# DLRM forward pass: embedding lookup, pairwise dot products, three-layer MLP

A Trainium2 kernel in raw Bass, and a series of changes to it. Each change is traced through the code, then its result is given.

The kernel runs a batch in tiles of 128 samples. GpSimd gathers the rows of the large tables by indirect DMA; the `PICKED` smallest tables are instead looked up by one-hot matmuls over a high and a low fp32r part of each table, with the one-hot rows built on VectorE and ScalarE. TensorE transposes the gathered rows into PSUM, the copies land in `ET`, and matmuls over groups of four samples give the pairwise products, which go through `gram` and DRAM into `zT` for three MLP layers. All five engines have hand-written streams inside one block, and explicit semaphores order the hand-overs, among them dependencies between two instructions of one engine such as the `Abs` and the `Relu` of `make_last_hot`. Most staging buffers have two slots, chosen by `k % 2`, `t % 2`, `m % 2` or `n % 2`.

## The kernel

This version passes the check below.

~~~python
import concourse.bass as bass
from concourse import mybir
from contextlib import ExitStack
def dlrm_tower(nc, dense_rows, ids, picked_ids, gathered_tables, picked_tables,
               w1_chunks, b1_cols, w2, b2_cols, w3_cols, out):
    fp32 = mybir.dt.float32
    fp32r = mybir.dt.float32r
    i32 = mybir.dt.int32
    ALU = mybir.AluOpType
    ACT = mybir.ActivationFunctionType
    P = 128
    B, FG = ids.shape
    FP = picked_ids.shape[0]
    F = FG + FP
    D = gathered_tables[0].shape[1]
    T = B // P
    S = 4
    G = P // S
    Q = 32
    QUADS = [list(range(f, min(f + 4, FG))) for f in range(0, FG, 4)]
    NQ = len(QUADS)
    GB = 4
    GU = 2 * GB
    U = G // GU
    J = F - 1
    W = (J - TAIL) // 2
    DN = dense_rows.shape[0]
    BLOCK_ROWS = [W * W, W * W, W * W, J * TAIL]
    ROWS = BLOCK_ROWS[:3] + [BLOCK_ROWS[3] + DN]
    NC = len(ROWS)
    N1 = w2.shape[0] // P
    N2 = w2.shape[1] // P
    ORDER = [0, 2, 1, 3]
    V = 125
    CH = [t.shape[0] // V for t in picked_tables]
    CM = max(CH)
    ctx = ExitStack()
    with ctx:
        def sb(name, shape, dt=fp32):
            return ctx.enter_context(nc.sbuf_tensor(name, shape, dt))
        def pb(name, shape, dt=fp32):
            return ctx.enter_context(nc.psum_tensor(name, shape, dt))
        def sem(name):
            return ctx.enter_context(nc.semaphore(name))
        ids_sb = sb("ids_sb", [P, T, FG], i32)
        pick_ids = sb("pick_ids", [V, 2, B], i32)
        row_int = sb("row_int", [V, 2, CM], i32)
        row_no = sb("row_no", [V, 2, CM])
        table = sb("table", [V, 2, CM, D])
        parts = sb("parts", [V, 2, 2, CM, D], fp32r)
        hot = sb("hot", [V, 2, CM, B], fp32r)
        ident = sb("ident", [P, P])
        rows = sb("rows", [P, 2, FG, D])
        ET = sb("ET", [P, T, G, S, Q])
        gram = sb("gram", [P, 2, J, G])
        zT = sb("zT", [P, T, NC, P])
        w1_sb = sb("w1_sb", [P, NC, N1 * P])
        w2_sb = sb("w2_sb", [P, N1, N2 * P])
        w3_sb = sb("w3_sb", [P, N2])
        b1_sb = sb("b1_sb", [P, N1])
        b2_sb = sb("b2_sb", [P, N2])
        h1 = sb("h1", [P, N1, P])
        h2 = sb("h2", [P, N2, P])
        y_sb = sb("y_sb", [1, B])
        psT = pb("psT", [P, 2, 4, P])
        psG = pb("psG", [P, 2, 2, 512])
        psH = pb("psH", [P, 2, 4, P])
        psY = psH[0:1, 0, 3, :]
        def h1_psum(t, n):
            return psG[:, n // 2, n % 2, 0:P] if t == T - 1 else psH[:, n // 2, n % 2, :]
        psP = psG[:, :, 0, :]
        blocks = nc.dram_tensor("pair_blocks", (T, 2, P, W * G), fp32, kind="Internal").ap()
        tail = nc.dram_tensor("pair_tail", (T, P, TAIL * G), fp32, kind="Internal").ap()
        ids_in = sem("ids_in")
        ident_zero = sem("ident_zero")
        ident_ready = sem("ident_ready")
        pad_zero = sem("pad_zero")
        gram_zero = sem("gram_zero")
        w1_in = sem("w1_in")
        w2_in = sem("w2_in")
        small_in = sem("small_in")
        dense_in = sem("dense_in")
        gathered = [[sem(f"gathered_{t}_{q}") for q in range(NQ)] for t in range(T)]
        pick_ids_in = [sem(f"pick_ids_in_{k}") for k in range(FP)]
        row_int_ready = sem("row_int_ready")
        row_no_ready = sem("row_no_ready")
        table_in = [sem(f"table_in_{k}") for k in range(FP)]
        distance_ready = sem("distance_ready")
        last_hot_ready = sem("last_hot_ready")
        hot_ready = sem("hot_ready")
        high_ready = sem("high_ready")
        low_ready = sem("low_ready")
        filled = sem("filled")
        picked = sem("picked")
        picked_out = sem("picked_out")
        et_dve = sem("et_dve")
        et_act = sem("et_act")
        multiplied = sem("multiplied")
        gram_dve = sem("gram_dve")
        gram_act = sem("gram_act")
        blocks_out = [sem(f"blocks_out_{t}") for t in range(T)]
        tail_out = [sem(f"tail_out_{t}") for t in range(T)]
        chunk_in = [[sem(f"chunk_in_{t}_{c}") for c in range(NC)] for t in range(T)]
        l1_done = sem("l1_done")
        l2_done = sem("l2_done")
        l3_done = sem("l3_done")
        h1_dve = sem("h1_dve")
        h1_act = sem("h1_act")
        h2_dve = sem("h2_dve")
        h2_act = sem("h2_act")
        y_ready = sem("y_ready")
        out_done = sem("out_done")
        def row_number(k, c):
            return row_no[:, int(CH[k] != min(CH)), c:c + 1]
        BY_DVE = [n >= NQ and n % 2 == 0 for n in range(T * NQ)]
        def wait_copied(eng, n):
            if sum(BY_DVE[:n]):
                eng.wait_ge(et_dve, sum(BY_DVE[:n]))
            if n - sum(BY_DVE[:n]):
                eng.wait_ge(et_act, n - sum(BY_DVE[:n]))
        def quad_views(n):
            fs = QUADS[n % NQ]
            return (ET[:, n // NQ, :, :, fs[0]:fs[-1] + 1],
                    psT[:, n % 2, 0:len(fs), :].rearrange("d f (s g) -> d g s f", s=S))
        def unit_views(m, s):
            t, u = divmod(m, U)
            src = psG[Q * s:Q * s + J, m % 2, :, 0:GB * S * J].rearrange(
                "i b (g c) -> i b g c", c=S * J)[:, :, :, J * s:J * (s + 1)]
            dst = gram[Q * s:Q * s + J, t % 2, :, GU * u:GU * (u + 1)].rearrange("i j (b g) -> i b g j", g=GB)
            return dst, src
        steps = []
        for t in range(T):
            for u in range(U):
                steps.append(("unit", U * t + u))
                if t < T - 1 and u >= 1:
                    steps.append(("quad", NQ * (t + 1) + u - 1))
            if t < T - 1:
                rest = [("quad", NQ * (t + 1) + q) for q in range(U - 1, NQ)]
                layers = [("layer1", t - 1), ("layer2", t - 1), ("layer3", t - 1)] if t >= 1 else []
                for x in range(max(len(rest), len(layers))):
                    steps += layers[x:x + 1] + rest[x:x + 1]
        steps += [("layer1", T - 2), ("layer2", T - 2), ("chunk", 0), ("chunk", 1), ("layer3", T - 2),
                  ("chunk", 2), ("chunk", 3), ("relu1", T - 1), ("layer2", T - 1), ("layer3", T - 1)]
        block = ctx.enter_context(nc.Block())
        @block.sync
        def _(sp):
            sp.dma_start(ids_sb[:, :, :], ids.rearrange("(t p) f -> p t f", p=P)).then_inc(ids_in, 16)
            for k in range(FP):
                if k >= 2:
                    sp.wait_ge(hot_ready, sum(CH[:k - 1]) - (k - 1))
                    sp.wait_ge(last_hot_ready, k - 1)
                if k >= 1:
                    sp.dma_start(pick_ids[:, k % 2, :], picked_ids[k].partition_broadcast(V)).then_inc(pick_ids_in[k], 16)
                if k >= 2:
                    sp.wait_ge(low_ready, k - 1)
                sp.dma_start(table[:, k % 2, 0:CH[k], :],
                             picked_tables[k].rearrange("(p c) d -> p c d", c=CH[k])).then_inc(table_in[k], 16)
            sp.dma_start(w1_sb[:, :, :], w1_chunks).then_inc(w1_in, 16)
            sp.dma_start(zT[BLOCK_ROWS[3]:ROWS[3], :, 3, :],
                         dense_rows.rearrange("k (t p) -> k t p", p=P)).then_inc(dense_in, 16)
            sp.dma_start(w2_sb[:, :, :], w2.rearrange("(k p) n -> p k n", p=P)).then_inc(w2_in, 16)
            sp.dma_start(b1_sb[:, :], b1_cols).then_inc(small_in, 16)
            sp.dma_start(b2_sb[:, :], b2_cols).then_inc(small_in, 16)
            sp.dma_start(w3_sb[:, :], w3_cols).then_inc(small_in, 16)
            def read_rows(t, c, block, i0, ni, w):
                src = block.rearrange("(s i) (j g) -> s i j g", s=S, g=G)[:, i0:i0 + ni, :, :].rearrange(
                    "s i j g -> (i j) s g")
                sp.dma_start(zT[0:ni * w, t, c, :].rearrange("r (s g) -> r s g", s=S), src
                             ).then_inc(chunk_in[t][c], 16)
            for t in range(T):
                sp.wait_ge(gram_dve, U * (t + 1))
                sp.wait_ge(gram_act, U * (t + 1))
                sp.dma_start(blocks[t].rearrange("b p c -> p b c"),
                             gram[:, t % 2, 0:2 * W, :].rearrange("p (b j) g -> p b (j g)", b=2)
                             ).then_inc(blocks_out[t], 16)
                sp.dma_start(tail[t], gram[:, t % 2, 2 * W:J, :].rearrange("p j g -> p (j g)")
                             ).then_inc(tail_out[t], 16)
                sp.wait_ge(blocks_out[t], 16)
                read_rows(t, 0, blocks[t, 0], 0, W, W)
                read_rows(t, 1, blocks[t, 1], 0, W, W)
                read_rows(t, 2, blocks[t, 1], W, W, W)
                sp.wait_ge(tail_out[t], 16)
                read_rows(t, 3, tail[t], 0, J, TAIL)
            sp.wait_ge(y_ready, T)
            sp.dma_start(out.rearrange("b o -> o b"), y_sb[:, :]).then_inc(out_done, 16)
            sp.wait_ge(out_done, 16)
        @block.gpsimd
        def _(pool):
            pool.memset(ident[:, :], 0.0).then_inc(ident_zero, 1)
            pool.wait_ge(ident_zero, 1)
            pool.affine_select(out=ident[:, :], in_=ident[:, :], compare_op=ALU.not_equal, fill=1.0, base=0,
                               pattern=[[-1, P]], channel_multiplier=1).then_inc(ident_ready, 1)
            pool.iota(row_int[:, 0, :], pattern=[[1, CM]], base=0, channel_multiplier=min(CH)).then_inc(row_int_ready, 1)
            pool.iota(row_int[:, 1, :], pattern=[[1, CM]], base=0, channel_multiplier=max(CH)).then_inc(row_int_ready, 1)
            pool.wait_ge(ids_in, 16)
            for t in range(T):
                if t >= 2:
                    pool.wait_ge(filled, NQ * (t - 1))
                for q in range(NQ):
                    for f in QUADS[q]:
                        pool.indirect_dma_start(
                            out=rows[:, t % 2, f, :], out_offset=None, in_=gathered_tables[f],
                            in_offset=bass.IndirectOffsetOnAxis(ap=ids_sb[:, t, f:f + 1], axis=0),
                        ).then_inc(gathered[t][q], 16)
        @block.tensor
        def _(pe):
            def transposes(n):
                t, q = divmod(n, NQ)
                pe.wait_ge(gathered[t][q], 16 * len(QUADS[q]))
                if n >= 2:
                    wait_copied(pe, n - 1)
                for x, f in enumerate(QUADS[q]):
                    last = pe.transpose(psT[:, n % 2, x, :], rows[:, t % 2, f, :], ident[:, :])
                last.then_inc(filled, 1)
            def pick(k):
                if k >= 2:
                    pe.wait_ge(picked_out, k - 1)
                for x, ready in enumerate((high_ready, low_ready)):
                    pe.wait_ge(ready, k + 1)
                    for c in range(CH[k]):
                        if x == 0:
                            if c < CH[k] - 1:
                                pe.wait_ge(hot_ready, sum(CH[:k]) - k + c + 1)
                            else:
                                pe.wait_ge(last_hot_ready, k + 1)
                        last = pe.matmul(psP[:, k % 2, :], parts[:, k % 2, x, c, :], hot[:, k % 2, c, :],
                                         start=x == 0 and c == 0, stop=x == 1 and c == CH[k] - 1)
                last.then_inc(picked, 1)
            def product_unit(m):
                t, u = divmod(m, U)
                if u == 0:
                    wait_copied(pe, NQ * (t + 1))
                if m == 0:
                    pe.wait_ge(picked_out, FP)
                if m >= 2:
                    pe.wait_ge(gram_dve, m - 1)
                    pe.wait_ge(gram_act, m - 1)
                for x in range(GU):
                    group = ET[:, t, GU * u + x, :, :]
                    stationary = group.rearrange("d s f -> d (s f)")[:, 0:Q * (S - 1) + J]
                    o = psG[0:Q * (S - 1) + J, m % 2, x // GB, S * J * (x % GB):S * J * (x % GB + 1)]
                    last = pe.matmul(o, stationary, group[:, :, 1:F], start=True, stop=True)
                last.then_inc(multiplied, 1)
            def layer1(t):
                for c in range(NC):
                    pe.wait_ge(chunk_in[t][c], 16)
                if t == 0:
                    pe.wait_ge(w1_in, 16)
                    pe.wait_ge(dense_in, 16)
                else:
                    pe.wait_ge(y_ready, t)
                    pe.wait_ge(h2_act, t)
                for n in range(N1):
                    for c in range(NC):
                        last = pe.matmul(psH[:, n // 2, n % 2, :], w1_sb[0:ROWS[c], c, P * n:P * (n + 1)],
                                         zT[0:ROWS[c], t, c, :], start=c == 0, stop=c == NC - 1)
                    if n % 2 == 1:
                        last.then_inc(l1_done, 1)
            def last_layer1(c):
                if c == 0:
                    pe.wait_ge(gram_dve, U * T)
                    pe.wait_ge(gram_act, U * T)
                pe.wait_ge(chunk_in[T - 1][c], 16)
                for n in ORDER:
                    last = pe.matmul(psG[:, n // 2, n % 2, 0:P], w1_sb[0:ROWS[c], c, P * n:P * (n + 1)],
                                     zT[0:ROWS[c], T - 1, c, :], start=c == 0, stop=c == NC - 1)
                    if c == NC - 1:
                        last.then_inc(l1_done, 1)
            def layer2(t):
                if t == 0:
                    pe.wait_ge(w2_in, 16)
                if t < T - 1:
                    pe.wait_ge(h1_dve, 2 * (t + 1))
                    pe.wait_ge(h1_act, 2 * (t + 1))
                for k in ORDER:
                    pe.wait_ge(h1_dve if k < 2 else h1_act, 2 * t + 1 + k % 2)
                    for n in range(N2):
                        last = pe.matmul(psH[:, n, 2, :], w2_sb[:, k, P * n:P * (n + 1)], h1[:, k, :],
                                         start=k == ORDER[0], stop=k == ORDER[-1])
                        if k == ORDER[-1]:
                            last.then_inc(l2_done, 1)
            def layer3(t):
                if t == 0:
                    pe.wait_ge(small_in, 48)
                pe.wait_ge(h2_dve, t + 1)
                pe.wait_ge(h2_act, t + 1)
                for k in range(N2):
                    last = pe.matmul(psY, w3_sb[:, k:k + 1], h2[:, k, :], start=k == 0, stop=k == N2 - 1)
                last.then_inc(l3_done, 1)
            pe.wait_ge(ident_ready, 1)
            for x in range(max(FP, NQ)):
                if x < FP:
                    pick(x)
                if x < NQ:
                    transposes(x)
            pe.wait_ge(pad_zero, T)
            for step, x in steps:
                if step == "unit":
                    product_unit(x)
                elif step == "quad":
                    transposes(x)
                elif step == "layer1":
                    layer1(x)
                elif step == "layer2":
                    layer2(x)
                elif step == "layer3":
                    layer3(x)
                elif step == "chunk":
                    last_layer1(x)
        @block.vector
        def _(dve):
            def quad_copy(n):
                if BY_DVE[n]:
                    dve.wait_ge(filled, n + 1)
                    dve.tensor_copy(*quad_views(n)).then_inc(et_dve, 1)
            def make_hot(k):
                dve.wait_ge(pick_ids_in[k], 16)
                if k >= 2:
                    dve.wait_ge(picked, k - 1)
                for c in range(CH[k] - 1):
                    dve.tensor_scalar(hot[:, k % 2, c, :], pick_ids[:, k % 2, :], row_number(k, c), None, ALU.is_equal
                                      ).then_inc(hot_ready, 1)
            def split_low(k):
                dve.wait_ge(high_ready, k + 1)
                dve.tensor_tensor(parts[:, k % 2, 1, 0:CH[k], :], table[:, k % 2, 0:CH[k], :],
                                  parts[:, k % 2, 0, 0:CH[k], :], ALU.subtract).then_inc(low_ready, 1)
            def unit_copies(m):
                if m // U >= 2:
                    dve.wait_ge(blocks_out[m // U - 2], 16)
                    dve.wait_ge(tail_out[m // U - 2], 16)
                dve.wait_ge(multiplied, m + 1)
                dve.tensor_copy(*unit_views(m, 0))
                dve.tensor_copy(*unit_views(m, 1)).then_inc(gram_dve, 1)
            def relu1(t):
                for n in range(2):
                    dve.wait_ge(l1_done, 2 * t + 1 + (2 * n if t == T - 1 else 0))
                    dve.tensor_scalar(h1[:, n, :], h1_psum(t, n), b1_sb[:, n:n + 1], 0.0, ALU.add, ALU.max
                                      ).then_inc(h1_dve, 1)
            def relu2(t):
                dve.wait_ge(l2_done, N2 * t + 1)
                dve.tensor_scalar(h2[:, 0, :], psH[:, 0, 2, :], b2_sb[:, 0:1], 0.0, ALU.add, ALU.max
                                  ).then_inc(h2_dve, 1)
            def take_y(t):
                dve.wait_ge(l3_done, t + 1)
                dve.tensor_copy(y_sb[:, P * t:P * (t + 1)], psY).then_inc(y_ready, 1)
            dve.memset(gram[:, :, :, :].rearrange("p b j g -> p (b j g)"), 0.0).then_inc(gram_zero, 1)
            dve.wait_ge(row_int_ready, 2)
            dve.tensor_copy(row_no[:, :, :], row_int[:, :, :]).then_inc(row_no_ready, 1)
            dve.wait_ge(row_no_ready, 1)
            for k in range(FP):
                make_hot(k)
                split_low(k)
            dve.wait_ge(small_in, 48)
            for step, x in steps:
                if step == "unit":
                    unit_copies(x)
                elif step == "quad":
                    quad_copy(x)
                elif step in ("layer1", "relu1"):
                    relu1(x)
                elif step == "layer2":
                    relu2(x)
                elif step == "layer3":
                    take_y(x)
        @block.scalar
        def _(act):
            def quad_copy(n):
                if not BY_DVE[n]:
                    act.wait_ge(filled, n + 1)
                    act.copy(*quad_views(n)).then_inc(et_act, 1)
            def pick_copy(k):
                act.wait_ge(picked, k + 1)
                act.copy(ET[:, :, :, :, FG + k], psP[:, k % 2, :].rearrange("d (t s g) -> d t g s", t=T, s=S)
                         ).then_inc(picked_out, 1)
            def split_high(k):
                act.wait_ge(table_in[k], 16)
                if k >= 2:
                    act.wait_ge(picked, k - 1)
                act.copy(parts[:, k % 2, 0, 0:CH[k], :], table[:, k % 2, 0:CH[k], :]).then_inc(high_ready, 1)
            def make_last_hot(k):
                columns = hot[:, k % 2, CH[k] - 1, :]
                act.wait_ge(pick_ids_in[k], 16)
                act.activation(columns, pick_ids[:, k % 2, :], ACT.Abs, bias=row_number(k, CH[k] - 1),
                               scale=-1.0).then_inc(distance_ready, 1)
                act.wait_ge(distance_ready, k + 1)
                act.activation(columns, columns, ACT.Relu, bias=1.0, scale=-1.0
                               ).then_inc(last_hot_ready, 1)
            def zero_pads(t):
                act.wait_ge(gram_zero, 1)
                act.copy(ET[:, t, :, :, F:Q].rearrange("d g s f -> d (g s) f"),
                         gram[:, 0, 0:S * (Q - F), :].rearrange("d f g -> d (f g)").rearrange(
                             "d (x f) -> d x f", f=Q - F)).then_inc(pad_zero, 1)
            def unit_copies(m):
                if m // U >= 2:
                    act.wait_ge(blocks_out[m // U - 2], 16)
                    act.wait_ge(tail_out[m // U - 2], 16)
                act.wait_ge(multiplied, m + 1)
                act.copy(*unit_views(m, 2))
                act.copy(*unit_views(m, 3)).then_inc(gram_act, 1)
            def relu1(t):
                for n in range(2, 4):
                    act.wait_ge(l1_done, 2 * t + 2 + (2 * (n - 2) if t == T - 1 else 0))
                    act.activation(h1[:, n, :], h1_psum(t, n), ACT.Relu, bias=b1_sb[:, n:n + 1]).then_inc(h1_act, 1)
            def relu2(t):
                act.wait_ge(l2_done, N2 * (t + 1))
                act.activation(h2[:, 1, :], psH[:, 1, 2, :], ACT.Relu, bias=b2_sb[:, 1:2]).then_inc(h2_act, 1)
            act.dma_start(pick_ids[:, 0, :], picked_ids[0].partition_broadcast(V)).then_inc(pick_ids_in[0], 16)
            act.wait_ge(row_no_ready, 1)
            split_high(0)
            make_last_hot(0)
            for x in range(max(FP, NQ)):
                if x + 1 < FP:
                    split_high(x + 1)
                    make_last_hot(x + 1)
                if x < FP:
                    pick_copy(x)
                if x < NQ:
                    quad_copy(x)
                if x < T:
                    zero_pads(x)
            act.wait_ge(small_in, 48)
            act.wait_ge(gram_zero, 1)
            for step, x in steps:
                if step == "unit":
                    unit_copies(x)
                elif step == "quad":
                    quad_copy(x)
                elif step in ("layer1", "relu1"):
                    relu1(x)
                elif step == "layer2":
                    relu2(x)
def feature_order(sizes, picked):
    by_size = sorted(range(len(sizes)), key=lambda f: (-sizes[f], f))
    gather, pick = by_size[:-picked], by_size[-picked:]
    return gather, pick[::-1]
def chunk_rows(features, n_dense):
    n = len(features)
    w = (n - 1 - TAIL) // 2
    def pair(i, j):
        a, b = sorted((features[i], features[j]))
        return a * n - a * (a + 1) // 2 + b - a - 1 if i < j else -1
    chunks = [[pair(i, j) for i in range(w) for j in range(1, w + 1)],
              [pair(i, j) for i in range(w) for j in range(w + 1, 2 * w + 1)],
              [pair(i, j) for i in range(w, 2 * w) for j in range(w + 1, 2 * w + 1)],
              [pair(i, j) for i in range(n - 1) for j in range(n - TAIL, n)]]
    chunks[3] += [n * (n - 1) // 2 + x for x in range(n_dense)]
    return [c + [-1] * (128 - len(c)) for c in chunks]
PICKED = 8
TAIL = 4
def kernel(**inputs):
    import numpy as np
    import concourse.bacc as bacc
    from concourse.bass_utils import run_bass_kernel_spmd
    def columns(v):
        return np.ascontiguousarray(np.asarray(v).reshape(-1, 128).T)
    ids = np.asarray(inputs["ids"])
    n_dense = inputs["dense_ctx"].shape[1]
    gather, pick = feature_order([inputs[f"tbl_{f}"].shape[0] for f in range(ids.shape[1])], PICKED)
    w1 = np.asarray(inputs["W_top1"])
    w1_chunks = np.zeros((128, 4, w1.shape[1]), w1.dtype)
    for c, chunk in enumerate(chunk_rows(gather + pick, n_dense)):
        for p, row in enumerate(chunk):
            if row >= 0:
                w1_chunks[p, c] = w1[row]
    arrays = {
        "in_dense": np.ascontiguousarray(np.asarray(inputs["dense_ctx"]).T),
        "in_ids": np.ascontiguousarray(ids[:, gather]),
        "in_picked_ids": np.ascontiguousarray(ids[:, pick].T),
        "in_w1": w1_chunks,
        "in_b1": columns(inputs["b_top1"]),
        "in_w2": np.ascontiguousarray(inputs["W_top2"]),
        "in_b2": columns(inputs["b_top2"]),
        "in_w3": columns(inputs["W_top3"]),
    }
    for f in gather + pick:
        arrays[f"in_tbl_{f}"] = np.ascontiguousarray(inputs[f"tbl_{f}"])
    nc = bacc.Bacc("TRN2", target_bir_lowering=False, num_devices=1)
    aps = {name: nc.dram_tensor(name, a.shape, mybir.dt.from_np(a.dtype), kind="ExternalInput").ap()
           for name, a in arrays.items()}
    out = nc.dram_tensor("out_y", (ids.shape[0], 1), mybir.dt.float32, kind="ExternalOutput").ap()
    dlrm_tower(nc, aps["in_dense"], aps["in_ids"], aps["in_picked_ids"],
               [aps[f"in_tbl_{f}"] for f in gather], [aps[f"in_tbl_{f}"] for f in pick],
               aps["in_w1"], aps["in_b1"], aps["in_w2"], aps["in_b2"], aps["in_w3"], out)
    r = run_bass_kernel_spmd(nc, [arrays], core_ids=[0])
    return r.results[0]["out_y"]
~~~

## The check

Each version is built for the chip and then run in the instruction-level simulator with its race detector on. The run must end, and the outputs must be finite and agree with the reference within bounds. A version can fail by a data race (a PSUM bank conflict among them), a semaphore race, a deadlock, NaN or inf, wrong values, a read of memory that it has not written, or a refusal by the build. The simulator fills memory that was never written with NaN and refuses most reads of bytes that still belong to an earlier tile.

## Change 1, to the kernel above

~~~diff
--- before.py
+++ after.py
@@ -48,6 +48,7 @@
         row_no = sb("row_no", [V, 2, CM])
         table = sb("table", [V, 2, CM, D])
         parts = sb("parts", [V, 2, 2, CM, D], fp32r)
+        distance = sb("distance", [V, B])
         hot = sb("hot", [V, 2, CM, B], fp32r)
         ident = sb("ident", [P, P])
         rows = sb("rows", [P, 2, FG, D])
@@ -378,12 +379,11 @@
                     act.wait_ge(picked, k - 1)
                 act.copy(parts[:, k % 2, 0, 0:CH[k], :], table[:, k % 2, 0:CH[k], :]).then_inc(high_ready, 1)
             def make_last_hot(k):
-                columns = hot[:, k % 2, CH[k] - 1, :]
                 act.wait_ge(pick_ids_in[k], 16)
-                act.activation(columns, pick_ids[:, k % 2, :], ACT.Abs, bias=row_number(k, CH[k] - 1),
+                act.activation(distance[:, :], pick_ids[:, k % 2, :], ACT.Abs, bias=row_number(k, CH[k] - 1),
                                scale=-1.0).then_inc(distance_ready, 1)
                 act.wait_ge(distance_ready, k + 1)
-                act.activation(columns, columns, ACT.Relu, bias=1.0, scale=-1.0
+                act.activation(hot[:, k % 2, CH[k] - 1, :], distance[:, :], ACT.Relu, bias=1.0, scale=-1.0
                                ).then_inc(last_hot_ready, 1)
             def zero_pads(t):
                 act.wait_ge(gram_zero, 1)
~~~

The change adds an SBUF buffer `distance` and has `make_last_hot` write the `Abs` result there instead of in place in `hot`, so that `Relu` reads `distance` and writes `hot`. Two things are to be checked: whether all buffers, `distance` included, fit in an SBUF partition, and whether `Relu` for one table has read `distance` before `Abs` for the next table overwrites it.

`psP[:, k % 2, :]` is 512 columns wide and takes a matmul over `hot`, so B is 512 and `distance` takes 2,048 bytes on a partition. The buffers that scale with `CM` cost 7,184 bytes per chunk and all others under 129,000 bytes even at F = Q. Eleven chunks plus `distance` therefore fit the 208 KiB that the Trainium skill (SBUF) calls usable. The table sizes are not printed; with `CM` up to eleven, space is not the fault.

`distance` has one slot, where `columns` alternated between halves of `hot` by `k % 2`. ACT runs `make_last_hot(0)`, then `split_high(1)` and `make_last_hot(1)`. Before the `Abs` of table 1 stand waits on `table_in[1]` and `pick_ids_in[1]`, two DMAs that SP issues without waiting on ACT; the `picked` wait begins at k = 2. `distance_ready` >= 1 covers nothing after the `Abs` of table 0, and ACT never waits on `last_hot_ready`. The second `Abs` thus writes `distance` unordered against the first `Relu`'s read.

Program order on ScalarE alone does not satisfy the detector, which asks for a semaphore between the two.

Verdict: it fails with a data race.

Result: the version failed with a data race.

~~~text
RaceCondition: Single-core race (core 0)
WRITE(distance) without proper synchronization with prior op READ(distance) which is Activation instruction #4, but this WRITE is only synchronized with Activation instructions through #3.
Prior Instruction I-1271 : ACT Activation wait:S[distance_ready]>=1 out=[dt.float32r@hot_set+3584:[[10240, 125], [1, 512]]] in=[dt.float32@distance_set:[[512, 125], [1, 512]], 1, -1, 0] func=ActivationFunctionType.Relu  update:S[last_hot_ready]++1
Current Instruction I-1275 : ACT Activation wait:S[pick_ids_in_1]>=16 out=[dt.float32@distance_set:[[512, 125], [1, 512]]] in=[dt.int32@pick_ids_set+512:[[1024, 125], [1, 512]], dt.float32@row_no_set+7:[[20, 125], [1, 1]], -1, 0] func=ActivationFunctionType.Abs  update:S[distance_ready]++1
~~~

## Change 2, to the kernel above

~~~diff
--- before.py
+++ after.py
@@ -445,7 +445,7 @@
               [pair(i, j) for i in range(n - 1) for j in range(n - TAIL, n)]]
     chunks[3] += [n * (n - 1) // 2 + x for x in range(n_dense)]
     return [c + [-1] * (128 - len(c)) for c in chunks]
-PICKED = 8
+PICKED = 7
 TAIL = 4
 def kernel(**inputs):
     import numpy as np
~~~

The change lowers `PICKED` from 8 to 7, so that one more table is gathered by indirect DMA and one fewer is picked by the one-hot matmul. Two things are to be checked: whether `row_number` still yields the right rows for every `CH` of the remaining picked tables, and whether the waits on `gathered`, `filled` and `picked_out` match the new `QUADS` and `FP`.

`table` holds row p * CH[k] + c at partition p, chunk c. `row_int` numbers its slot 0 with `channel_multiplier=min(CH)` and slot 1 with `max(CH)`, and `row_number` takes slot 0 when `CH[k]` equals `min(CH)`. This is right exactly when every `CH` is the minimum or the maximum, which the passing kernel's eight tables already need. `pick` is the tail of `by_size`, so 7 drops the largest of the eight. The minimum stays; each of the others equals the minimum or the old maximum. If one still has the old maximum, slot 1 is unchanged; if none does, all equal the minimum and use slot 0.

Each gather adds 16 to `gathered[t][q]`, and `transposes` waits for `16 * len(QUADS[q])` on that quad's own semaphore. `filled` rises once per quad, and GpSimd reuses `rows[:, t % 2]` after `NQ * (t - 1)`. `pick_copy` raises `picked_out` seven times, and unit 0 waits for `FP` = 7. The ramp runs `max(FP, NQ)` >= 7 turns, so all four `zero_pads` are still issued. `chunk_rows(gather + pick, n_dense)` rebuilds the weight rows in the new feature order.

Verdict: it passes the check.

Result: the version passed the check.

## Change 3, on top of change 2

~~~diff
--- before.py
+++ after.py
@@ -48,6 +48,7 @@
         row_no = sb("row_no", [V, 2, CM])
         table = sb("table", [V, 2, CM, D])
         parts = sb("parts", [V, 2, 2, CM, D], fp32r)
+        distance = sb("distance", [V, B])
         hot = sb("hot", [V, 2, CM, B], fp32r)
         ident = sb("ident", [P, P])
         rows = sb("rows", [P, 2, FG, D])
@@ -378,12 +379,11 @@
                     act.wait_ge(picked, k - 1)
                 act.copy(parts[:, k % 2, 0, 0:CH[k], :], table[:, k % 2, 0:CH[k], :]).then_inc(high_ready, 1)
             def make_last_hot(k):
-                columns = hot[:, k % 2, CH[k] - 1, :]
                 act.wait_ge(pick_ids_in[k], 16)
-                act.activation(columns, pick_ids[:, k % 2, :], ACT.Abs, bias=row_number(k, CH[k] - 1),
+                act.activation(distance[:, :], pick_ids[:, k % 2, :], ACT.Abs, bias=row_number(k, CH[k] - 1),
                                scale=-1.0).then_inc(distance_ready, 1)
                 act.wait_ge(distance_ready, k + 1)
-                act.activation(columns, columns, ACT.Relu, bias=1.0, scale=-1.0
+                act.activation(hot[:, k % 2, CH[k] - 1, :], distance[:, :], ACT.Relu, bias=1.0, scale=-1.0
                                ).then_inc(last_hot_ready, 1)
             def zero_pads(t):
                 act.wait_ge(gram_zero, 1)
~~~

The change adds a buffer `distance` of shape `[V, B]`, which takes the `Abs` result in `make_last_hot` and feeds the `Relu` that writes `hot`. Two things are to be checked: whether `distance` is free of pending reads when the next `make_last_hot` writes it, and whether the SBUF allocations with `distance` added stay within a partition.

`make_last_hot(k)` writes `distance` with `Abs`, waits for `distance_ready` >= k + 1, and reads `distance` with `Relu`, which raises `last_hot_ready`. There is one `distance` for all seven tables. ACT issues `make_last_hot(0)`, then at x = 0 the copy of `split_high(1)` and the `Abs` of table 1.

The waits in between are `table_in[1]` and `pick_ids_in[1]`. SP issues both DMAs with its `k >= 2` waits skipped, so neither shows that ACT's `Relu` is done. The `picked` wait in `split_high` also starts at k = 2. Only PE and SP wait on `last_hot_ready`, while ACT has, of its own work, seen just `distance_ready` = 1, the end of the first `Abs`. The write of `distance` for table 1 races with the read by the `Relu` of table 0. Program order on ScalarE is not enough for the detector, which demands a semaphore.

As for space, `distance` takes 512 * 4 = 2,048 bytes. Buffers scaling with `CM` cost 7,184 bytes per chunk and the rest under 130,000 at F = Q, so up to eleven chunks, a count that the code does not print, fit 208 KiB.

Verdict: it fails with a data race.

Result: the version failed with a data race.

~~~text
RaceCondition: Single-core race (core 0)
WRITE(distance) without proper synchronization with prior op READ(distance) which is Activation instruction #4, but this WRITE is only synchronized with Activation instructions through #3.
Prior Instruction I-1236 : ACT Activation wait:S[distance_ready]>=1 out=[dt.float32r@hot_set+3584:[[10240, 125], [1, 512]]] in=[dt.float32@distance_set:[[512, 125], [1, 512]], 1, -1, 0] func=ActivationFunctionType.Relu  update:S[last_hot_ready]++1
Current Instruction I-1240 : ACT Activation wait:S[pick_ids_in_1]>=16 out=[dt.float32@distance_set:[[512, 125], [1, 512]]] in=[dt.int32@pick_ids_set+512:[[1024, 125], [1, 512]], dt.float32@row_no_set+7:[[20, 125], [1, 1]], -1, 0] func=ActivationFunctionType.Abs  update:S[distance_ready]++1
~~~

## Change 4, on top of change 2

~~~diff
--- before.py
+++ after.py
@@ -17,6 +17,7 @@
     S = 4
     G = P // S
     Q = 32
+    PAD = Q - F
     QUADS = [list(range(f, min(f + 4, FG))) for f in range(0, FG, 4)]
     NQ = len(QUADS)
     GB = 4
@@ -48,10 +49,11 @@
         row_no = sb("row_no", [V, 2, CM])
         table = sb("table", [V, 2, CM, D])
         parts = sb("parts", [V, 2, 2, CM, D], fp32r)
+        distance = sb("distance", [V, B])
         hot = sb("hot", [V, 2, CM, B], fp32r)
         ident = sb("ident", [P, P])
         rows = sb("rows", [P, 2, FG, D])
-        ET = sb("ET", [P, T, G, S, Q])
+        ET = sb("ET", [P, T, G * S * F + PAD])
         gram = sb("gram", [P, 2, J, G])
         zT = sb("zT", [P, T, NC, P])
         w1_sb = sb("w1_sb", [P, NC, N1 * P])
@@ -112,6 +114,7 @@
         out_done = sem("out_done")
         def row_number(k, c):
             return row_no[:, int(CH[k] != min(CH)), c:c + 1]
+        embeddings = ET[:, :, 0:G * S * F].rearrange("d t (g s f) -> d t g s f", s=S, f=F)
         BY_DVE = [n >= NQ and n % 2 == 0 for n in range(T * NQ)]
         def wait_copied(eng, n):
             if sum(BY_DVE[:n]):
@@ -120,7 +123,7 @@
                 eng.wait_ge(et_act, n - sum(BY_DVE[:n]))
         def quad_views(n):
             fs = QUADS[n % NQ]
-            return (ET[:, n // NQ, :, :, fs[0]:fs[-1] + 1],
+            return (embeddings[:, n // NQ, :, :, fs[0]:fs[-1] + 1],
                     psT[:, n % 2, 0:len(fs), :].rearrange("d f (s g) -> d g s f", s=S))
         def unit_views(m, s):
             t, u = divmod(m, U)
@@ -236,9 +239,10 @@
                     pe.wait_ge(gram_dve, m - 1)
                     pe.wait_ge(gram_act, m - 1)
                 for x in range(GU):
-                    group = ET[:, t, GU * u + x, :, :]
-                    stationary = group.rearrange("d s f -> d (s f)")[:, 0:Q * (S - 1) + J]
-                    o = psG[0:Q * (S - 1) + J, m % 2, x // GB, S * J * (x % GB):S * J * (x % GB + 1)]
+                    first = S * F * (GU * u + x)
+                    group = ET[:, t, first:first + S * F].rearrange("d (s f) -> d s f", s=S)
+                    stationary = bass.AP(tensor=group.tensor, offset=group.offset, ap=[group.ap[0], [F, S], [1, Q]])
+                    o = psG[:, m % 2, x // GB, S * J * (x % GB):S * J * (x % GB + 1)]
                     last = pe.matmul(o, stationary, group[:, :, 1:F], start=True, stop=True)
                 last.then_inc(multiplied, 1)
             def layer1(t):
@@ -293,7 +297,7 @@
                     pick(x)
                 if x < NQ:
                     transposes(x)
-            pe.wait_ge(pad_zero, T)
+            pe.wait_ge(pad_zero, 1)
             for step, x in steps:
                 if step == "unit":
                     product_unit(x)
@@ -344,6 +348,7 @@
                 dve.wait_ge(l3_done, t + 1)
                 dve.tensor_copy(y_sb[:, P * t:P * (t + 1)], psY).then_inc(y_ready, 1)
             dve.memset(gram[:, :, :, :].rearrange("p b j g -> p (b j g)"), 0.0).then_inc(gram_zero, 1)
+            dve.memset(ET[:, :, G * S * F:], 0.0).then_inc(pad_zero, 1)
             dve.wait_ge(row_int_ready, 2)
             dve.tensor_copy(row_no[:, :, :], row_int[:, :, :]).then_inc(row_no_ready, 1)
             dve.wait_ge(row_no_ready, 1)
@@ -370,7 +375,7 @@
                     act.copy(*quad_views(n)).then_inc(et_act, 1)
             def pick_copy(k):
                 act.wait_ge(picked, k + 1)
-                act.copy(ET[:, :, :, :, FG + k], psP[:, k % 2, :].rearrange("d (t s g) -> d t g s", t=T, s=S)
+                act.copy(embeddings[:, :, :, :, FG + k], psP[:, k % 2, :].rearrange("d (t s g) -> d t g s", t=T, s=S)
                          ).then_inc(picked_out, 1)
             def split_high(k):
                 act.wait_ge(table_in[k], 16)
~~~

The change packs `ET` to `F` columns per sample with `PAD` columns at the end, zeroes those by a vector memset, reads overlapping stationary windows, and declares `distance`. Two things are to be checked: whether every access to `ET`, in `product_unit` and `zero_pads` alike, suits its new shape, and whether `pad_zero` reaching 1 means that the memset has finished.

`ET` now has three dimensions. `quad_views` and `pick_copy` reach it through `embeddings`, which splits the columns back into g, s and f. `product_unit` builds `stationary` as `ap=[group.ap[0], [F, S], [1, Q]]`: four windows of 32 columns, F apart. `zT` has 128 partitions for W * W rows, so W is at most 11, J at most 27 and F at most 28. With F below 32 the windows overlap and the two free dimensions cannot merge into one. A stationary operand is a list of columns with a single step, and the version it starts from flattened it by `rearrange("d s f -> d (s f)")`. The build refuses this matmul.

`zero_pads` still indexes `ET[:, t, :, :, F:Q]`, five indices on three dimensions. That second fault is met later: the block functions are traced in the order written, so `product_unit(0)` under `@block.tensor` precedes `@block.scalar`.

`pad_zero` is raised once by the memset, but `zero_pads` also names it, for T = 4 more. A count of 1 does not single out the memset; tracing stops before this can matter.

Verdict: the build refuses it.

Result: the version was refused by the build.

~~~text
AssertionError: matmul: the stationary operand (lhsT) lowers to [[13844, 128], [27, 4], [1, 32]], which must be a [K, M] pattern with exactly one free dimension (got 3 dims including the partition dim); slice or rearrange lhsT so its free dims merge (the compiler back end: "RHS AP can only have one free dimension")
  line 486, in kernel: dlrm_tower(nc, aps["in_dense"], aps["in_ids"], aps["in_picked_ids"],
  line 208, in dlrm_tower: @block.tensor
  line 303, in _: product_unit(x)
  line 246, in product_unit: last = pe.matmul(o, stationary, group[:, :, 1:F], start=True, stop=True)
~~~

## Change 5, on top of change 2

This one passes the check and is taken as given; later changes start from it.

~~~diff
--- before.py
+++ after.py
@@ -48,6 +48,7 @@
         row_no = sb("row_no", [V, 2, CM])
         table = sb("table", [V, 2, CM, D])
         parts = sb("parts", [V, 2, 2, CM, D], fp32r)
+        distance = sb("distance", [V, B])
         hot = sb("hot", [V, 2, CM, B], fp32r)
         ident = sb("ident", [P, P])
         rows = sb("rows", [P, 2, FG, D])
~~~

## Change 6, on top of change 5

~~~diff
--- before.py
+++ after.py
@@ -17,6 +17,7 @@
     S = 4
     G = P // S
     Q = 32
+    PAD = Q - F
     QUADS = [list(range(f, min(f + 4, FG))) for f in range(0, FG, 4)]
     NQ = len(QUADS)
     GB = 4
@@ -52,7 +53,7 @@
         hot = sb("hot", [V, 2, CM, B], fp32r)
         ident = sb("ident", [P, P])
         rows = sb("rows", [P, 2, FG, D])
-        ET = sb("ET", [P, T, G, S, Q])
+        ET = sb("ET", [P, T, G * S * F + PAD])
         gram = sb("gram", [P, 2, J, G])
         zT = sb("zT", [P, T, NC, P])
         w1_sb = sb("w1_sb", [P, NC, N1 * P])
@@ -113,6 +114,7 @@
         out_done = sem("out_done")
         def row_number(k, c):
             return row_no[:, int(CH[k] != min(CH)), c:c + 1]
+        embeddings = ET[:, :, 0:G * S * F].rearrange("d t (g s f) -> d t g s f", s=S, f=F)
         BY_DVE = [n >= NQ and n % 2 == 0 for n in range(T * NQ)]
         def wait_copied(eng, n):
             if sum(BY_DVE[:n]):
@@ -121,7 +123,7 @@
                 eng.wait_ge(et_act, n - sum(BY_DVE[:n]))
         def quad_views(n):
             fs = QUADS[n % NQ]
-            return (ET[:, n // NQ, :, :, fs[0]:fs[-1] + 1],
+            return (embeddings[:, n // NQ, :, :, fs[0]:fs[-1] + 1],
                     psT[:, n % 2, 0:len(fs), :].rearrange("d f (s g) -> d g s f", s=S))
         def unit_views(m, s):
             t, u = divmod(m, U)
@@ -237,9 +239,10 @@
                     pe.wait_ge(gram_dve, m - 1)
                     pe.wait_ge(gram_act, m - 1)
                 for x in range(GU):
-                    group = ET[:, t, GU * u + x, :, :]
-                    stationary = group.rearrange("d s f -> d (s f)")[:, 0:Q * (S - 1) + J]
-                    o = psG[0:Q * (S - 1) + J, m % 2, x // GB, S * J * (x % GB):S * J * (x % GB + 1)]
+                    first = S * F * (GU * u + x)
+                    group = ET[:, t, first:first + S * F].rearrange("d (s f) -> d s f", s=S)
+                    stationary = bass.AP(tensor=group.tensor, offset=group.offset, ap=[group.ap[0], [F, S], [1, Q]])
+                    o = psG[:, m % 2, x // GB, S * J * (x % GB):S * J * (x % GB + 1)]
                     last = pe.matmul(o, stationary, group[:, :, 1:F], start=True, stop=True)
                 last.then_inc(multiplied, 1)
             def layer1(t):
@@ -294,7 +297,7 @@
                     pick(x)
                 if x < NQ:
                     transposes(x)
-            pe.wait_ge(pad_zero, T)
+            pe.wait_ge(pad_zero, 1)
             for step, x in steps:
                 if step == "unit":
                     product_unit(x)
@@ -345,6 +348,7 @@
                 dve.wait_ge(l3_done, t + 1)
                 dve.tensor_copy(y_sb[:, P * t:P * (t + 1)], psY).then_inc(y_ready, 1)
             dve.memset(gram[:, :, :, :].rearrange("p b j g -> p (b j g)"), 0.0).then_inc(gram_zero, 1)
+            dve.memset(ET[:, :, G * S * F:], 0.0).then_inc(pad_zero, 1)
             dve.wait_ge(row_int_ready, 2)
             dve.tensor_copy(row_no[:, :, :], row_int[:, :, :]).then_inc(row_no_ready, 1)
             dve.wait_ge(row_no_ready, 1)
@@ -371,7 +375,7 @@
                     act.copy(*quad_views(n)).then_inc(et_act, 1)
             def pick_copy(k):
                 act.wait_ge(picked, k + 1)
-                act.copy(ET[:, :, :, :, FG + k], psP[:, k % 2, :].rearrange("d (t s g) -> d t g s", t=T, s=S)
+                act.copy(embeddings[:, :, :, :, FG + k], psP[:, k % 2, :].rearrange("d (t s g) -> d t g s", t=T, s=S)
                          ).then_inc(picked_out, 1)
             def split_high(k):
                 act.wait_ge(table_in[k], 16)
@@ -379,18 +383,12 @@
                     act.wait_ge(picked, k - 1)
                 act.copy(parts[:, k % 2, 0, 0:CH[k], :], table[:, k % 2, 0:CH[k], :]).then_inc(high_ready, 1)
             def make_last_hot(k):
-                columns = hot[:, k % 2, CH[k] - 1, :]
                 act.wait_ge(pick_ids_in[k], 16)
-                act.activation(columns, pick_ids[:, k % 2, :], ACT.Abs, bias=row_number(k, CH[k] - 1),
+                act.activation(distance[:, :], pick_ids[:, k % 2, :], ACT.Abs, bias=row_number(k, CH[k] - 1),
                                scale=-1.0).then_inc(distance_ready, 1)
                 act.wait_ge(distance_ready, k + 1)
-                act.activation(columns, columns, ACT.Relu, bias=1.0, scale=-1.0
+                act.activation(hot[:, k % 2, CH[k] - 1, :], distance[:, :], ACT.Relu, bias=1.0, scale=-1.0
                                ).then_inc(last_hot_ready, 1)
-            def zero_pads(t):
-                act.wait_ge(gram_zero, 1)
-                act.copy(ET[:, t, :, :, F:Q].rearrange("d g s f -> d (g s) f"),
-                         gram[:, 0, 0:S * (Q - F), :].rearrange("d f g -> d (f g)").rearrange(
-                             "d (x f) -> d x f", f=Q - F)).then_inc(pad_zero, 1)
             def unit_copies(m):
                 if m // U >= 2:
                     act.wait_ge(blocks_out[m // U - 2], 16)
@@ -417,8 +415,6 @@
                     pick_copy(x)
                 if x < NQ:
                     quad_copy(x)
-                if x < T:
-                    zero_pads(x)
             act.wait_ge(small_in, 48)
             act.wait_ge(gram_zero, 1)
             for step, x in steps:
~~~

The change packs `ET` to `F` columns per sample plus a memset tail, drops `zero_pads`, reads overlapping stationary windows, and routes the `Abs` result through `distance`. Two things are to be checked: whether every `ET` column that a `stationary` window covers is written and waited for before its matmul, and whether each `Relu` has read `distance` before the next `Abs` overwrites it.

A window begins at F * s inside its group and covers 32 columns: F of its own sample and `PAD` of what follows. The last one in a tile ends exactly at `G * S * F + PAD`. `quad_copy` writes the gathered columns, ordered by `wait_copied(pe, NQ * (t + 1))`; `pick_copy` writes the rest, ordered by `picked_out` >= `FP`; the memset writes the tail and is now the only instruction raising `pad_zero`, awaited at 1. The data is all there.

`distance` has one slot. Between the `Relu` of table 0 and the `Abs` of table 1 stand waits on `table_in[1]` and `pick_ids_in[1]` only, and ACT never waits on `last_hot_ready`, so the `Abs` is unordered against that `Relu`. The race detector can see that only in a kernel that has been built.

What decides comes earlier, in the shape of `stationary`. Its free dimensions are `[F, S], [1, Q]`. W * W rows must fit `zT`'s 128 partitions, so F is at most 28, and steps of F cannot merge with runs of 32. A stationary operand allows one free dimension, so the build refuses the first matmul of `product_unit(0)`.

Verdict: the build refuses it.

Result: the version was refused by the build.

~~~text
AssertionError: matmul: the stationary operand (lhsT) lowers to [[13844, 128], [27, 4], [1, 32]], which must be a [K, M] pattern with exactly one free dimension (got 3 dims including the partition dim); slice or rearrange lhsT so its free dims merge (the compiler back end: "RHS AP can only have one free dimension")
  line 478, in kernel: dlrm_tower(nc, aps["in_dense"], aps["in_ids"], aps["in_picked_ids"],
  line 208, in dlrm_tower: @block.tensor
  line 303, in _: product_unit(x)
  line 246, in product_unit: last = pe.matmul(o, stationary, group[:, :, 1:F], start=True, stop=True)
~~~
